# A change to a kernel

A Trainium2 kernel in Tile for eight cores. Each change is traced through the code before it is run; then its result is given, and at the end why.

## The inputs

From the reference program:

~~~python
kernel_name = 'mk_xattn_ffn_d2_seqx_r4_cdb3c2'
~~~

The reference program's inputs, by name, type and shape, before any split over the cores:

~~~text
x: bfloat16 [32, 128, 1024]
ctx_4096: bfloat16 [32, 128, 1024]
L0_ffn_W_base: bfloat16 [1024, 1024]
L0_ffn_b_base: bfloat16 [1024]
L0_ffn_W_router: bfloat16 [8, 1024]
L0_ffn_A_stack: bfloat16 [8, 16, 1024]
L0_ffn_B_stack: bfloat16 [8, 1024, 16]
L1_xattn_Wq: bfloat16 [128, 128]
L1_xattn_bq: bfloat16 [128]
L1_xattn_Wk: bfloat16 [128, 128]
L1_xattn_bk: bfloat16 [128]
L1_xattn_Wv: bfloat16 [128, 128]
L1_xattn_bv: bfloat16 [128]
L1_xattn_Wo: bfloat16 [128, 128]
L1_xattn_bo: bfloat16 [128]
L1_ffn_A: bfloat16 [4, 16, 1024]
L1_ffn_B: bfloat16 [4, 1024, 16]
L1_ffn_Wr: bfloat16 [4, 1024]
~~~

## The kernel

This version passes the check below.

~~~python
import numpy as np
import ml_dtypes
import concourse.bass as bass
import concourse.tile as tile
from concourse import mybir
from concourse.libnrt import PhysicalAddress, get_dma_mask_from_physical, logical_to_physical_core_id
F32 = mybir.dt.float32
BF = mybir.dt.bfloat16
ALU = mybir.AluOpType
ACT = mybir.ActivationFunctionType
AX = mybir.AxisListType
NB = 4
NBC = 2
NEG = -1.0e30
OFFSET = [0.0, 8.0, 28.0, 42.0]
def input_shard_spec():
    s = ("core_a", "core_b", "hbm")
    return {"x": (s, None, None), "ctx_4096": (s, None, None)}
def _dft_tables():
    l = np.arange(128)
    f, fi, h = np.arange(65), np.arange(1, 64), np.arange(64) + 0.5
    def c(ff):
        return np.cos(2 * np.pi * np.outer(ff, l) / 128)
    def s(ff):
        return -np.sin(2 * np.pi * np.outer(ff, l) / 128)
    def clamp(m):
        m = m.copy()
        m[:, 127] -= m.sum(1)
        return m
    w = np.full((65, 1), 2.0)
    w[0] = w[64] = 1.0
    g = np.vstack([w * c(f), 2 * s(fi)]) / 128
    go = 2 / 128 * np.vstack([c(h), s(h)])
    mb = np.vstack([c(f), c(fi)]).T
    mb[127, 0] += 128
    gc = g.copy()
    gc[0] = 0
    return [
        np.vstack([c(f), s(fi)]).T, np.vstack([s(f), c(fi)]).T,
        mb, np.vstack([s(f), -s(fi)]).T,
        clamp(np.vstack([c(h), c(h)])).T, clamp(np.vstack([s(h), -s(h)])).T,
        np.vstack([c(f), -s(fi)]).T, np.vstack([s(f), -c(fi)]).T,
        np.vstack([c(h), -s(h)]).T, np.vstack([s(h), -c(h)]).T,
        gc, 0.5 * g, 0.5 * go, np.eye(128),
    ]
def _tables():
    dft = np.concatenate(_dft_tables(), axis=1)
    p = np.arange(128)
    h, t = p // 16, p % 16
    sel = np.zeros((128, 16, 128))
    for i in range(16):
        sel[:, i, :] = (t[:, None] == i) & (h[:, None] == p[None, :] // 16)
    key = np.arange(32)
    mask = np.where((key[None] >= t[:, None]) & (key[None] <= t[:, None] + 15), 0.0, NEG)
    hm = ((h % 4)[:, None] == np.arange(4)[None]).astype(float)
    og = (p[:, None] // 32 == np.arange(4)[None]).astype(float)
    rest = np.concatenate([sel.reshape(128, -1), mask, hm, og], axis=1)
    return dft.astype(ml_dtypes.bfloat16), rest.astype(ml_dtypes.bfloat16)
def kernel(tc, ins, outs):
    nc = tc.nc
    out = outs[0]
    V, S, G, T = nc.vector, nc.scalar, nc.gpsimd, nc.tensor
    dft_np, rest_np = _tables()
    dft_d = nc.inline_tensor(dft_np, name="dft_tab")
    rest_d = nc.inline_tensor(rest_np, name="rest_tab")
    zero_d = nc.inline_tensor(np.zeros((128, 8192), ml_dtypes.bfloat16), name="zero_tab")
    from contextlib import ExitStack
    es = ExitStack()
    with es:
        cst = es.enter_context(tc.tile_pool(name="cst", bufs=1))
        psA_pool = es.enter_context(tc.tile_pool(name="psA", bufs=3, space=bass.MemoryType.PSUM))
        psB_pool = es.enter_context(tc.tile_pool(name="psB", bufs=2, space=bass.MemoryType.PSUM))
        sm = es.enter_context(tc.tile_pool(name="sm", bufs=3))
        def psA():
            return psA_pool.tile([128, 1024], F32, name="psA", tag="psA")
        def psB():
            return psB_pool.tile([128, 512], F32, name="psB", tag="psB")
        def psBb():
            return psB_pool.tile([128, 1024], BF, name="psBb", tag="psB")
        xs, cs = [], []
        dft = cst.tile([128, 14 * 128], BF, name="dft")
        rest = cst.tile([128, 2088], BF, name="rest")
        for b in range(NB):
            xb = cst.tile([128, 1024], BF, name=f"x{b}")
            cb = cst.tile([128, 1040], BF, name=f"c{b}")
            xs.append(xb)
            cs.append(cb)
        nc.sync.dma_start(out=xs[0][:], in_=ins["x"][0])
        nc.sync.dma_start(out=dft[:], in_=dft_d[:])
        nc.sync.dma_start(out=cs[0][:, 8:1032], in_=ins["ctx_4096"][0])
        nc.sync.dma_start(out=xs[1][:], in_=ins["x"][1])
        nc.sync.dma_start(out=cs[1][:, 8:1032], in_=ins["ctx_4096"][1])
        for b in range(NB):
            G.memset(cs[b][:, 0:8], 0.0)
            G.memset(cs[b][:, 1032:1040], 0.0)
        MA, MC, MB, MD, MBo, MDo, ME, MF, MEo, MFo, MG, MGe, MGo, ID = [
            dft[:, i * 128:(i + 1) * 128] for i in range(14)]
        NS = 2
        kps = [cst.tile([128, 1040], BF, name=f"kp{i}") for i in range(NS)]
        ptbd = [cst.tile([128, 16, 4, 128], BF, name=f"ptbd{i}") for i in range(NS)]
        vz = [cst.tile([128, 16, 8, 32], BF, name=f"vz{i}") for i in range(NS)]
        for i in range(NS):
            G.memset(kps[i][:, 0:8], 0.0)
            G.memset(kps[i][:, 1032:1040], 0.0)
        sums = {}
        recv = [nc.dram_tensor(f"recv_buf{b}", [8, 128, 1024], BF) for b in range(NB)]
        bqko = cst.tile([128, 4], BF, name="bqko")
        brow = cst.tile([1, 1024], BF, name="brow")
        bvraw = cst.tile([1, 128], BF, name="bvraw")
        ones = cst.tile([1, 128], BF, name="ones")
        mhalf = cst.tile([128, 1], F32, name="mhalf")
        V.memset(mhalf[:], -0.5)
        A0T = cst.tile([128, 8, 136], BF, name="A0T")
        WbT = cst.tile([128, 8, 1024], BF, name="WbT")
        B0T = cst.tile([128, 1024], BF, name="B0T")
        A1T = cst.tile([128, 8, 68], BF, name="A1T")
        B1T = cst.tile([64, 1024], BF, name="B1T")
        wT = cst.tile([128, 4, 128], BF, name="wT")
        bia = cst.tile([128, 3], F32, name="bia")
        vedge = cst.tile([1, 2, 4, 32], BF, name="vedge")
        hmf = cst.tile([128, 4], F32, name="hmf")
        wk = es.enter_context(tc.tile_pool(name="wk", bufs=2))
        A0raw = wk.tile([128, 1024], BF, name="A0raw", tag="q")
        A1raw = wk.tile([68, 1024], BF, name="A1raw", tag="q")
        W0raw = wk.tile([8, 1024], BF, name="W0raw", tag="P")
        B0raw = wk.tile([128, 8, 8, 16], BF, name="B0raw", tag="rex")
        B1raw = wk.tile([128, 8, 4, 16], BF, name="B1raw", tag="rex")
        wqkvo = wk.tile([128, 4, 128], BF, name="wqkvo", tag="o")
        Wbraw = ptbd[1][:].rearrange("p a b c -> p (a b c)").rearrange("p (n d) -> p n d", n=8)
        nc.sync.dma_start(out=A0raw[:], in_=ins["L0_ffn_A_stack"].rearrange("e r d -> (e r) d"))
        nc.sync.dma_start(out=W0raw[:], in_=ins["L0_ffn_W_router"][:, :])
        nc.sync.dma_start(out=Wbraw, in_=ins["L0_ffn_W_base"].rearrange("(n p) d -> p n d", p=128))
        nc.sync.dma_start(out=brow[:], in_=ins["L0_ffn_b_base"].rearrange("(a d) -> a d", a=1))
        for e in range(8):
            nc.sync.dma_start(out=B0raw[:, :, e, :], in_=ins["L0_ffn_B_stack"][e].rearrange("(n p) r -> p n r", p=128))
        nc.sync.dma_start(out=xs[2][:], in_=ins["x"][2])
        nc.sync.dma_start(out=cs[2][:, 8:1032], in_=ins["ctx_4096"][2])
        nc.sync.dma_start(out=rest[:], in_=rest_d[:])
        for i, n in enumerate(["q", "k", "v", "o"]):
            nc.sync.dma_start(out=wqkvo[:, i, :], in_=ins["L1_xattn_W" + n][:, :])
        for i, n in enumerate(["q", "k", "o", "v"]):
            nc.sync.dma_start(out=bqko[:, i:i + 1], in_=ins["L1_xattn_b" + n].rearrange("(d a) -> d a", a=1))
        nc.sync.dma_start(out=bvraw[:], in_=ins["L1_xattn_bv"].rearrange("(a d) -> a d", a=1))
        nc.sync.dma_start(out=A1raw[0:64, :], in_=ins["L1_ffn_A"].rearrange("e r d -> (e r) d"))
        nc.sync.dma_start(out=A1raw[64:68, :], in_=ins["L1_ffn_Wr"][:, :])
        for e in range(4):
            nc.sync.dma_start(out=B1raw[:, :, e, :], in_=ins["L1_ffn_B"][e].rearrange("(n p) r -> p n r", p=128))
        nc.sync.dma_start(out=xs[3][:], in_=ins["x"][3])
        nc.sync.dma_start(out=cs[3][:, 8:1032], in_=ins["ctx_4096"][3])
        def windows(t):
            a = t[:, 0:1024]
            return bass.AP(a.tensor, a.offset, [list(a.ap[0]), [16, 64], [1, 32]])
        V.memset(ones[:], 1.0)
        V.memset(vedge[:], 0.0)
        V.memset(vedge[:, 0, 0, 0:8], -1.0)
        V.memset(vedge[:, 1, 3, 24:32], -1.0)
        sel = rest[:, 0:2048].rearrange("p (t c) -> p t c", t=16)
        mask = rest[:, 2048:2080]
        og = rest[:, 2084:2088]
        def tr(ps, src, m):
            T.transpose(ps, src, ID[:m, :m])
        def weights():
            yield 1.0
            pst = psBb()
            for n in range(8):
                tr(pst[:, n * 128:(n + 1) * 128], A0raw[:, n * 128:(n + 1) * 128], 128)
            S.copy(A0T[:, :, 0:128], pst[:].rearrange("p (n c) -> p n c", n=8))
            yield 1.0
            pst = psBb()
            for n in range(8):
                tr(pst[:, n * 8:(n + 1) * 8], W0raw[:, n * 128:(n + 1) * 128], 8)
            S.copy(A0T[:, :, 128:136], pst[:, 0:64].rearrange("p (n c) -> p n c", n=8))
            for d in range(8):
                yield 1.0
                pst = psBb()
                for n in range(8):
                    tr(pst[:, n * 128:(n + 1) * 128], Wbraw[:, n, d * 128:(d + 1) * 128], 128)
                S.copy(WbT[:, d, :], pst[:])
            yield 1.0
            pst = psBb()
            for n in range(8):
                tr(pst[:, n * 128:(n + 1) * 128], B0raw[:, n, :, :].rearrange("p e r -> p (e r)"), 128)
            S.copy(B0T[:], pst[:])
            for i in range(NS):
                nc.sync.dma_start(out=vz[i][:].rearrange("p a b c -> p (a b c)"), in_=zero_d[:, 0:4096])
                nc.sync.dma_start(out=ptbd[i][:].rearrange("p a b c -> p (a b c)"), in_=zero_d[:, :])
            yield 1.0
            pst = psBb()
            for n in range(4):
                tr(pst[:, n * 128:(n + 1) * 128], wqkvo[:, n, :], 128)
            S.copy(wT[:], pst[:, 0:512].rearrange("p (n c) -> p n c", n=4))
            S.mul(bia[:, 0:1], bqko[:, 0:1], 0.25)
            S.copy(bia[:, 1:2], bqko[:, 1:2])
            V.tensor_copy(hmf[:], rest[:, 2080:2084])
            pso = psB()
            T.matmul(pso[:, 0:1], wT[:, 3, :], bqko[:, 3:4], start=True, stop=False)
            T.matmul(pso[:, 0:1], ID, bqko[:, 2:3], start=False, stop=True)
            V.tensor_copy(bia[:, 2:3], pso[:, 0:1])
            yield 1.0
            cm = sm.tile([128, 1], F32, name="cm")
            V.tensor_reduce(cm[0:68, :], A1raw[:], AX.X, ALU.add)
            V.tensor_scalar(cm[0:68, :], cm[0:68, :], 1.0 / 1024, None, ALU.mult)
            V.tensor_scalar(A1raw[:], A1raw[:], cm[0:68, 0:1], None, ALU.subtract)
            pst = psBb()
            for n in range(8):
                tr(pst[:, n * 68:(n + 1) * 68], A1raw[:, n * 128:(n + 1) * 128], 68)
            S.copy(A1T[:], pst[:, 0:544].rearrange("p (n c) -> p n c", n=8))
            yield 1.0
            pst = psBb()
            for n in range(8):
                tr(pst[0:64, n * 128:(n + 1) * 128], B1raw[:, n, :, :].rearrange("p e r -> p (e r)"), 128)
            S.copy(B1T[:], pst[0:64, :])
        def mm2(ps, lhsT, rhs, start, stop):
            for j in range(2):
                T.matmul(ps[:, j * 512:(j + 1) * 512], lhsT, rhs[:, j * 512:(j + 1) * 512], start=start, stop=stop)
        def layernorm(src, dst):
            st = sm.tile([128, 2, 6], F32, name="st")
            mv = sm.tile([128, 2], F32, name="mv")
            rs = sm.tile([128, 1], F32, name="rs")
            for j in range(2):
                V.bn_stats(out=st[:, j, :], in_=src[:, j * 512:(j + 1) * 512])
            V.bn_aggr(out=mv[:], in_=st[:])
            G.tensor_scalar(rs[:], mv[:, 1:2], 1e-5, None, ALU.add)
            G.tensor_tensor(rs[:], rs[:], mhalf[:], ALU.pow)
            V.tensor_scalar(dst, src, mv[:, 0:1], rs[:, 0:1], ALU.subtract, ALU.mult)
        def pool_stats(src, sx):
            sq = wk.tile([128, 1024], BF, name="sq", tag="xn")
            s2 = sm.tile([128, 1], F32, name="s2")
            mv = sm.tile([128, 1], F32, name="mv1")
            t = sm.tile([128, 1], F32, name="t1")
            rs = sm.tile([128, 1], F32, name="rs")
            S.activation(sq[:], src, ACT.Square, accum_out=s2[:])
            G.tensor_scalar(mv[:], sx, 1.0 / 1024, None, ALU.mult)
            G.tensor_scalar(t[:], mv[:], mv[:, 0:1], 1e-5, ALU.mult, ALU.subtract)
            G.tensor_scalar(t[:], s2[:], 1.0 / 1024, t[:, 0:1], ALU.mult, ALU.subtract)
            G.tensor_tensor(rs[:], t[:], mhalf[:], ALU.pow)
            return mv, rs
        def l0_attn(b):
            x, c = xs[b], cs[b][:, 8:1032]
            xn = wk.tile([128, 1024], BF, name="xn")
            layernorm(x[:], xn[:])
            yield 3.5
            sp = []
            for m in (MB, MD, MBo, MDo):
                p = psA()
                mm2(p, m, c, True, True)
                t = wk.tile([128, 1024], BF, name=f"sp{len(sp)}")
                S.copy(t[:], p[:])
                sp.append(t)
                yield 1.1
            Bt, Dt, Bo, Do = sp
            pr = []
            for m, t in ((MA, Bt), (MC, Dt)):
                p = psA()
                mm2(p, m, xn, True, True)
                q = wk.tile([128, 1024], BF, name=f"pr{len(pr)}", tag=f"pw{len(pr)}")
                V.tensor_tensor(q[:], p[:], t[:], ALU.mult)
                pr.append(q)
                yield 1.4
            cor = psA()
            for k in range(8):
                sl = slice(k * 128, (k + 1) * 128)
                T.matmul(cor[:, sl], pr[0][:, sl], MG, start=True, stop=False)
                T.matmul(cor[:, sl], pr[1][:, sl], MG, start=False, stop=True)
            top = sm.tile([128, 8, 8], F32, name="top")
            cr = wk.tile([128, 8, 128], F32, name="cr", bufs=1)
            v9 = sm.tile([128, 8], F32, name="v9")
            nv1 = sm.tile([128, 8], F32, name="nv1")
            ssum = sm.tile([128, 8], F32, name="ssum")
            rsum = sm.tile([128, 8], F32, name="rsum")
            e = wk.tile([128, 8, 128], BF, name="e", bufs=1)
            cs_ = wk.tile([128, 8, 128], F32, name="corS", bufs=1)
            S.copy(cs_[:], cor[:].rearrange("p (k t) -> p k t", k=8))
            w = wk.tile([128, 8, 128], BF, name="w")
            for k in range(8):
                V.max(out=top[:, k, :], in_=cs_[:, k, :])
            V.tensor_scalar(nv1[:], top[:, :, 0], -1.0, None, ALU.mult)
            yield 3.2
            for k in range(8):
                S.activation(e[:, k, :], cs_[:, k, :], ACT.Exp, bias=nv1[:, k:k + 1])
                V.match_replace(out=cr[:, k, :], in_to_replace=top[:, k, :], in_values=cs_[:, k, :], imm_value=-3.0e38)
            yield 2.0
            V.tensor_reduce(v9[:], cr[:], AX.X, ALU.max)
            for k in range(8):
                V.scalar_tensor_tensor(w[:, k, :], cs_[:, k, :], v9[:, k:k + 1], e[:, k, :], ALU.is_ge, ALU.mult, accum_out=ssum[:, k:k + 1])
            V.reciprocal(rsum[:], ssum[:])
            yield 3.5
            G.tensor_tensor(w[:], w[:], rsum[:].unsqueeze(2).broadcast_to([128, 8, 128]), ALU.mult)
            pt = psBb()
            for k in range(8):
                tr(pt[:, k * 128:(k + 1) * 128], w[:, k, :], 128)
            wt = wk.tile([128, 1024], BF, name="wt", tag="w")
            S.copy(wt[:], pt[:])
            yield 4.0
            prs = []
            for m, t in ((ME, Bt), (MF, Dt), (MEo, Bo), (MFo, Do)):
                p = psA()
                mm2(p, m, wt, True, True)
                q = wk.tile([128, 1024], BF, name=f"pw{len(prs)}")
                V.tensor_tensor(q[:], p[:], t[:], ALU.mult)
                prs.append(q)
                yield 1.2
            p = psA()
            mm2(p, ID, x, True, False)
            for i, m in enumerate((MGe, MGe, MGo, MGo)):
                mm2(p, m, prs[i], False, i == 3)
            S.copy(x[:], p[:])
            yield 4.0
        def transpose_x(xn):
            pt = psBb()
            for k in range(8):
                tr(pt[:, k * 128:(k + 1) * 128], xn[:, k * 128:(k + 1) * 128], 128)
            xT = wk.tile([128, 8, 128], BF, name="xT")
            S.copy(xT[:], pt[:].rearrange("p (n c) -> p n c", n=8))
            return xT
        def moe_gate(hl, E, scale, rs=None):
            nh = E * 16
            hs = sm.tile([128, nh + 8], F32, name=f"hs{E}")
            if E < 8:
                G.memset(hs[:, nh + E:nh + 8], NEG)
            S.copy(hs[:, 0:nh + E], hl[:, 0:nh + E])
            lg = hs[:, nh:nh + 8]
            t8 = sm.tile([128, 8], F32, name="t8")
            V.max(out=t8[:], in_=lg)
            nm = sm.tile([128, 1], F32, name="nm")
            ex = sm.tile([128, 8], F32, name="ex")
            if rs is None:
                V.tensor_scalar(nm[:], t8[:, 0:1], -1.0, None, ALU.mult)
                S.activation(ex[:], lg, ACT.Exp, bias=nm[:, 0:1])
            else:
                V.tensor_scalar(nm[:], t8[:, 0:1], rs[:, 0:1], -1.0, ALU.mult, ALU.mult)
                S.activation(ex[:], lg, ACT.Exp, bias=nm[:, 0:1], scale=rs[:, 0:1])
            g = sm.tile([128, 8], F32, name="g")
            gs = sm.tile([128, 1], F32, name="gs")
            V.scalar_tensor_tensor(g[:], lg, t8[:, 1:2], ex[:], ALU.is_ge, ALU.mult, accum_out=gs[:])
            gr = sm.tile([128, 1], F32, name="gr")
            V.reciprocal(gr[:], gs[:])
            if rs is not None:
                V.tensor_scalar(gr[:], gr[:], rs[:, 0:1], None, ALU.mult)
            V.tensor_scalar(g[:], g[:], gr[:, 0:1], scale, ALU.mult, ALU.mult)
            h = sm.tile([128, E, 16], BF, name=f"h{E}")
            V.tensor_tensor(h[:], hs[:, 0:nh].rearrange("p (e r) -> p e r", e=E), g[:, 0:E].unsqueeze(2).broadcast_to([128, E, 16]), ALU.mult)
            pt = psBb()
            tr(pt[0:nh, 0:128], h[:].rearrange("p e r -> p (e r)"), 128)
            hT = sm.tile([nh, 128], BF, name=f"hT{E}")
            V.tensor_copy(hT[:], pt[0:nh, 0:128])
            return hT
        def l0_ffn(b, x1):
            xn = wk.tile([128, 1024], BF, name="xn")
            layernorm(x1[:], xn[:])
            yield 3.5
            xT = transpose_x(xn)
            yield 1.8
            hl = psB()
            for k in range(8):
                T.matmul(hl[:, 0:136], xT[:, k, :], A0T[:, k, :], start=(k == 0), stop=(k == 7))
            hT = moe_gate(hl, 8, 2.0)
            yield 4.5
            p = psA()
            for k in range(8):
                mm2(p, xT[:, k, :], WbT[:, k, :], k == 0, False)
            mm2(p, ID, x1, False, False)
            mm2(p, ones[:], brow, False, False)
            mm2(p, hT[:], B0T, False, True)
            sx = sm.tile([128, 1], F32, name="sx", bufs=8)
            S.activation(x1[:], p[:], ACT.Identity, accum_out=sx[:])
            sums[b] = sx
            yield 5.5
        def l1_attn(b, x2):
            cpad = cs[b]
            vzb, ptb = vz[b % NS], ptbd[b % NS]
            kp = kps[b % NS]
            p = psA()
            mm2(p, wT[:, 1, :], cpad[:, 8:1032], True, True)
            S.activation(kp[:, 8:1032], p[:], ACT.Identity, bias=bia[:, 1:2])
            cw = wk.tile([128, 64, 32], BF, name="cw", tag="P")
            G.tensor_copy(cw[:], windows(cpad))
            yield 1.5
            for g in range(2):
                pv = psA()
                for i in range(8):
                    tl = g * 8 + i
                    o = pv[:, i * 128:(i + 1) * 128]
                    lh = cw[:, tl * 4:tl * 4 + 4, :].rearrange("p n k -> p (n k)")
                    edge = tl in (0, 15)
                    T.matmul(o, lh, wT[:, 2, :], start=True, stop=not edge)
                    if edge:
                        T.matmul(o, vedge[:, tl // 15].rearrange("p n k -> p (n k)"), bvraw[:], start=False, stop=True)
                pvr = pv[:].rearrange("p (i h two d) -> p i h two d", i=8, two=2, d=16)
                for par in range(2):
                    S.copy(vzb[:, g * 8:(g + 1) * 8, par::2, par * 16:par * 16 + 16], pvr[:, :, :, par, :])
                yield 2.0
            xn = wk.tile([128, 1024], BF, name="xn")
            mv, rs = pool_stats(x2[:], sums[b][:])
            V.tensor_scalar(xn[:], x2[:], mv[:, 0:1], rs[:, 0:1], ALU.subtract, ALU.mult)
            yield 3.5
            p = psA()
            mm2(p, wT[:, 0, :], xn, True, True)
            q = wk.tile([128, 1024], BF, name="q")
            S.activation(q[:], p[:], ACT.Identity, bias=bia[:, 0:1], scale=0.25)
            qb = wk.tile([128, 64, 4, 16], BF, name="qb")
            for h in range(4):
                V.tensor_scalar(qb[:, :, h, :], q[:].rearrange("p (n t) -> p n t", t=16), hmf[:, h:h + 1], None, ALU.mult)
            yield 3.5
            def qkblock(bl, hh):
                r = slice(64 * hh, 64 * hh + 64)
                return qb[r, bl, :, :].rearrange("p h t -> p (h t)"), kp[r, bl * 16:bl * 16 + 32]
            nm = sm.tile([128, 64], BF, name="nmx")
            E = wk.tile([128, 64, 32], BF, name="E", tag="P")
            for hf in range(2):
                p = psA()
                for j in range(2):
                    T.matmul(p[:, j * 512:(j + 1) * 512], ID, mask.unsqueeze(1).broadcast_to([128, 16, 32]), start=True, stop=False, skip_group_check=True)
                    for n in range(16):
                        for hh in range(2):
                            qq, kk = qkblock(hf * 32 + j * 16 + n, hh)
                            T.matmul(p[64 * hh:64 * hh + 64, j * 512 + n * 32:j * 512 + n * 32 + 32], qq, kk, start=False, stop=False, skip_group_check=True)
                V.tensor_reduce(nm[:, hf * 32:hf * 32 + 32], p[:].rearrange("p (n k) -> p n k", k=32), AX.X, ALU.max, negate=True)
                for j in range(2):
                    o = hf * 32 + j * 16
                    T.matmul(p[:, j * 512:(j + 1) * 512], ID, nm[:, o:o + 16].unsqueeze(2).broadcast_to([128, 16, 32]), start=False, stop=True, skip_group_check=True)
                S.activation(E[:, hf * 32:hf * 32 + 32, :], p[:].rearrange("p (n k) -> p n k", k=32), ACT.Exp)
                yield 4.0
            P = wk.tile([128, 16, 128], BF, name="P", tag="PT", bufs=1)
            for hf in range(2):
                pt = psBb()
                for i in range(8):
                    tl = hf * 8 + i
                    tr(pt[:, i * 128:(i + 1) * 128], E[:, tl * 4:tl * 4 + 4, :].rearrange("p n k -> p (n k)"), 128)
                tls = slice(hf * 8, hf * 8 + 8)
                S.copy(P[:, tls, :], pt[:].rearrange("p (i c) -> p i c", i=8))
                for g in range(4):
                    r = slice(32 * g, 32 * g + 32)
                    (V if g < 3 else G).tensor_copy(ptb[r, tls, g, :], P[r, tls, :])
                yield 1.5
            ss = sm.tile([128, 64], F32, name="ss")
            rsb = sm.tile([128, 64], BF, name="rsb")
            pss = psB()
            for tl in range(16):
                T.matmul(pss[:, tl * 4:tl * 4 + 4], P[:, tl, :], og, start=True, stop=True)
            V.reciprocal(ss[:], pss[:, 0:64])
            G.tensor_copy(rsb[:], ss[:])
            yield 3.0
            pe = psA()
            for t in range(16):
                T.matmul(pe[:, t * 64:(t + 1) * 64], sel[:, t, :], rsb[:], start=True, stop=True)
            rex = wk.tile([128, 64, 16], BF, name="rex")
            S.copy(rex[:], pe[:].rearrange("p (t n) -> p n t", t=16))
            yield 2.0
            pa = psA()
            for tl in range(16):
                for h in range(8):
                    T.matmul(pa[32 * (h // 2):32 * (h // 2) + 32, tl * 64:(tl + 1) * 64], vzb[:, tl, h, :], ptb[:, tl, :, h * 16:(h + 1) * 16],
                             start=(h % 2 == 0), stop=(h % 2 == 1), skip_group_check=True)
            at = wk.tile([128, 1024], BF, name="at", tag="q")
            V.tensor_tensor(at[:], pa[:], rex[:].rearrange("p n t -> p (n t)"), ALU.mult)
            yield 5.5
            p = psA()
            mm2(p, wT[:, 3, :], at, True, False)
            mm2(p, ID, x2, False, True)
            sx = sm.tile([128, 1], F32, name="sx", bufs=8)
            S.activation(x2[:], p[:], ACT.Identity, bias=bia[:, 2:3], accum_out=sx[:])
            sums[b] = sx
            yield 3.0
        def l1_ffn(b, x3, os):
            mv, rs = pool_stats(x3[:], sums[b][:])
            xT = transpose_x(x3)
            yield 2.0
            hl = psB()
            for k in range(8):
                T.matmul(hl[:, 0:68], xT[:, k, :], A1T[:, k, :], start=(k == 0), stop=(k == 7))
            hT = moe_gate(hl, 4, 4.0, rs)
            yield 4.5
            p = psA()
            mm2(p, ID, x3, True, False)
            mm2(p, hT[:], B1T, False, True)
            o = wk.tile([128, 1024], BF, name="o")
            S.copy(o[:], p[:])
            os[b] = o
            yield 2.0
        def route(arm, rank):
            src = arm.logical - arm.logical % 8 + rank
            me = logical_to_physical_core_id(src, arm.node_id_4, trn_type="TRN2")
            to = logical_to_physical_core_id(src - rank, arm.node_id_4, trn_type="TRN2")
            return PhysicalAddress.from_phys(to), get_dma_mask_from_physical(me, to)
        outv = out.rearrange("(r b) l d -> b r l d", b=NB)
        with tc.collective(replica_groups=[list(range(8))], shared_outs=[r[:] for r in recv], sems=6) as cc:
            os = {}
            finished = [False] * NB
            def batch(b):
                yield from l0_attn(b)
                yield from l0_ffn(b, xs[b])
                while b >= NS and not finished[b - NS]:
                    yield 1.0
                yield from l1_attn(b, xs[b])
                finished[b] = True
                yield from l1_ffn(b, xs[b], os)
                if b < NBC:
                    inc = cc.remote_dma_broadcast_einops(recv[b][:], os[b][:], remote_sem=cc.sems[b], repeat="R p f -> S R p f")
                    cc.wait_inc(cc.sems[b], inc, acquire=[recv[b][:]])
            live = [[OFFSET[b], b, batch(b)] for b in range(NB)]
            live.append([9.0, NB, weights()])
            while live:
                cur = min(live, key=lambda v: (v[0], v[1]))
                step = next(cur[2], None)
                if step is None:
                    live.remove(cur)
                else:
                    cur[0] += step
            pieces = [(2, 0, 64), (2, 64, 128), (3, 0, 64), (3, 64, 128)]
            for arm in tc.SwitchCoreId([mybir.EngineType.Pool, mybir.EngineType.SP], n=256):
                rank = arm.logical % 8
                if rank == 0:
                    total = sum(bin(route(arm, r)[1]).count("1") for r in range(1, 8))
                    for b in range(NBC):
                        nc.sync.dma_start(out=outv[b], in_=recv[b][:])
                    for k, (b, lo, hi) in enumerate(pieces):
                        if lo == 0:
                            nc.sync.dma_start(out=out[b], in_=os[b][:])
                        cc.wait_inc(cc.sems[NBC + k], total, acquire=[recv[b][:, lo:hi, :]])
                        nc.sync.dma_start(out=outv[b, 1:8, lo:hi, :], in_=recv[b][1:8, lo:hi, :])
                else:
                    dst, msk = route(arm, rank)
                    for k, (b, lo, hi) in enumerate(pieces):
                        cc.remote_dma(recv[b][rank, lo:hi, :], os[b][lo:hi, :], remote_sem=cc.sems[NBC + k], pid=dst.pnc, routing_id=dst.rid, dma_engine_mask=msk)
~~~

## The check

Each version is built for the chip and then run in the instruction-level simulator with its race detector on. The run must end, and the outputs must be finite and agree with the reference within bounds. A version can fail by a data race, a semaphore race, a deadlock, NaN or inf, wrong values, a read of memory that it has not written, or a refusal by the build. The simulator fills memory that was never written with NaN and refuses most reads of bytes that still belong to an earlier tile. Tile gives a tile its slot at its first write; tiles of one tag take their slots in the order in which the code first writes them, while other ready work may be reordered; a deadlock over slots is found when the kernel is built.

## Change 1, to the kernel above

~~~diff
--- before.py
+++ after.py
@@ -12,7 +12,7 @@
 NB = 4
 NBC = 2
 NEG = -1.0e30
-OFFSET = [0.0, 8.0, 28.0, 42.0]
+START = [0.0, 2.0, 20.0, 35.0]
 def input_shard_spec():
     s = ("core_a", "core_b", "hbm")
     return {"x": (s, None, None), "ctx_4096": (s, None, None)}
@@ -56,6 +56,69 @@
     og = (p[:, None] // 32 == np.arange(4)[None]).astype(float)
     rest = np.concatenate([sel.reshape(128, -1), mask, hm, og], axis=1)
     return dft.astype(ml_dtypes.bfloat16), rest.astype(ml_dtypes.bfloat16)
+GATE = [("P", 0.5), ("A", 0.2), ("D", 0.3), ("A", 0.3), ("D", 0.9), ("P", 0.1), ("D", 0.15)]
+STEPS = (
+    [([], [("D", 1.3), ("G", 0.9), ("D", 0.5)])]
+    + [([], [("P", 0.5), ("A", 0.9)])] * 4
+    + [([0, 1], [("P", 0.5), ("D", 1.15)]), ([0, 2], [("P", 0.5), ("D", 1.15)])]
+    + [([5, 6], [("P", 1.0), ("A", 0.9), ("D", 1.7)]), ([7], [("A", 1.0), ("D", 1.6), ("A", 1.4)]), ([8], [("D", 3.4)])]
+    + [([9], [("G", 1.85), ("P", 0.6), ("A", 0.9)])]
+    + [([10], [("P", 0.5), ("D", 1.15)])] * 4
+    + [([11, 12, 13, 14], [("P", 2.1), ("A", 0.9)])]
+    + [([15], [("D", 1.3), ("G", 0.9), ("D", 0.5)]), ([16], [("P", 0.5), ("A", 0.9)]), ([17], GATE), ([17], [("P", 5.0), ("A", 1.0)])]
+    + [([], [("P", 0.5), ("A", 1.0), ("G", 1.8)]), ([20], [("P", 0.9), ("A", 1.0)]), ([20], [("P", 0.9), ("A", 1.0)])]
+    + [([18, 19], [("A", 0.9), ("G", 1.4), ("D", 0.5)]), ([23], [("P", 0.5), ("A", 1.0), ("D", 1.6)])]
+    + [([24, 20], [("P", 1.8), ("D", 1.15), ("P", 0.5), ("A", 0.9)])] * 2
+    + [([25], [("P", 0.6), ("A", 0.9), ("D", 1.0)]), ([26], [("P", 0.6), ("A", 0.9), ("D", 1.0)])]
+    + [([28], [("P", 0.4), ("D", 0.2), ("G", 0.2)]), ([29], [("P", 0.6), ("A", 0.9)]), ([28, 22], [("P", 3.8), ("D", 1.15)])]
+    + [([30, 31], [("P", 1.0), ("A", 1.0)])]
+    + [([32], [("P", 0.6), ("A", 1.8)]), ([33], GATE), ([34], [("P", 1.0), ("A", 0.9)])]
+)
+LOCKS = {7: (9, "cor"), 27: (31, "pt")}
+def _order(nw):
+    free = dict.fromkeys("PADG", 0.0)
+    ends = [[] for _ in range(NB)]
+    held = {}
+    wt, wn, last = 9.0, 0, [0.0] * NB
+    seq = []
+    while True:
+        best = None
+        for b in range(NB):
+            k = len(ends[b])
+            if k == len(STEPS):
+                continue
+            if k == 20 and b >= 2 and len(ends[b - 2]) < 33:
+                continue
+            if k in LOCKS and held.get(LOCKS[k][1]) not in (None, b):
+                continue
+            t = max([START[b], last[b]] + [ends[b][d] for d in STEPS[k][0]])
+            t = max(t, free[STEPS[k][1][0][0]])
+            if best is None or (t, b) < best[:2]:
+                best = (t, b, k)
+        if wn < nw:
+            t = max(wt, free["P"])
+            if best is None or t < best[0]:
+                seq.append(NB)
+                wn += 1
+                free["P"] = t + 0.6
+                free["A"] = max(free["A"], t + 0.8) + 0.9
+                wt = t + 1.2
+                continue
+        if best is None:
+            return seq
+        t, b, k = best
+        if k in LOCKS:
+            held[LOCKS[k][1]] = b
+        last[b] = t
+        for e, d in STEPS[k][1]:
+            t = max(t, free[e]) + d
+            free[e] = t
+            t += 0.2
+        ends[b].append(t)
+        for a, (z, name) in LOCKS.items():
+            if k == z:
+                held[name] = None
+        seq.append(b)
 def kernel(tc, ins, outs):
     nc = tc.nc
     out = outs[0]
@@ -486,27 +549,20 @@
         outv = out.rearrange("(r b) l d -> b r l d", b=NB)
         with tc.collective(replica_groups=[list(range(8))], shared_outs=[r[:] for r in recv], sems=6) as cc:
             os = {}
-            finished = [False] * NB
             def batch(b):
                 yield from l0_attn(b)
                 yield from l0_ffn(b, xs[b])
-                while b >= NS and not finished[b - NS]:
-                    yield 1.0
                 yield from l1_attn(b, xs[b])
-                finished[b] = True
                 yield from l1_ffn(b, xs[b], os)
                 if b < NBC:
                     inc = cc.remote_dma_broadcast_einops(recv[b][:], os[b][:], remote_sem=cc.sems[b], repeat="R p f -> S R p f")
                     cc.wait_inc(cc.sems[b], inc, acquire=[recv[b][:]])
-            live = [[OFFSET[b], b, batch(b)] for b in range(NB)]
-            live.append([9.0, NB, weights()])
-            while live:
-                cur = min(live, key=lambda v: (v[0], v[1]))
-                step = next(cur[2], None)
-                if step is None:
-                    live.remove(cur)
-                else:
-                    cur[0] += step
+            gens = [batch(b) for b in range(NB)] + [weights()]
+            for st in _order(24):
+                next(gens[st], None)
+            for g in gens:
+                for _ in g:
+                    pass
             pieces = [(2, 0, 64), (2, 64, 128), (3, 0, 64), (3, 64, 128)]
             for arm in tc.SwitchCoreId([mybir.EngineType.Pool, mybir.EngineType.SP], n=256):
                 rank = arm.logical % 8
~~~

### Trace

1. The hunks, in order.
- `OFFSET = [0.0, 8.0, 28.0, 42.0]` becomes `START = [0.0, 2.0, 20.0, 35.0]`, the earliest model times of the four batches.
- New `GATE`, `STEPS`, `LOCKS` and `_order` are host Python. They return the order in which the generators are resumed. They touch no memory, but they fix the first-write order of every tag: `psA` (3 slots), `psB` (2), the `wk` tags (2 unless given) and the `sm` tags (3 unless given).
- The `finished` loop goes. `_order` holds step 20 of batch b until `len(ends[b - 2])` reaches 33.
- The driver becomes `for st in _order(24): next(gens[st], None)`, followed by a drain of every generator.

2. Do the indices of `STEPS` match the yields? `l0_attn` yields 1+4+2+1+1+1+1+4+1 = 16 times (steps 0-15). `l0_ffn` yields 4 times (16-19), `l1_attn` 1+2+1+1+2+2+1+1+1+1 = 13 (20-32) and `l1_ffn` 3 (33-35). The list has 1+4+2+3+1+4+1 = 16, then 4, 3, 2, 2, 2, 3, 1 and 3, giving 36. They match. `len(ends) >= 33` means that step 32 is out, so reuse of `vz` and `ptbd` keeps its order.

3. Do the locks cover the single-buffer tiles? `cs_` is written in step 7, `cr` and `e` in step 8, and step 9 reads them last. The lock "cor" spans 7 to 9. `P` (tag "PT") lives in 27-29 and its lock spans 27 to 31. Both hold. `LOCKS` names no other tag, so the two-slot tags of steps 0-19 rest on the model times alone.

4. Which two-slot tiles live long? `t = wk.tile([128, 1024], BF, name=f"sp{len(sp)}")` gives sp0 to sp3, one tag each, since all four are needed at once. They are written in steps 1-4. Their last reads are `V.tensor_tensor(q[:], p[:], t[:], ALU.mult)` in steps 11, 12, 13 and 14 for sp0, sp1, sp2 and sp3. Two batches may hold them. A third batch's sp tiles get their slots only after step 11 and its successors of one of the first two have run. The order has to be run by hand.

5. `_order`, first trips.
- b0 step 0 at t=0 leaves D at 3.1 and ends at 3.3. b0 steps 1-4 start at 0, 0.5, 1.0 and 1.5, leaving P at 2.0 and A at 4.3.
- b1 step 0 at 3.1 leaves D at 6.2 and ends at 6.4. b1 step 1 is at 3.1.
- b0 steps 5 and 6 are at 3.6 and 4.1, leaving D at 8.5; step 6 ends at 8.7.
- b1 steps 2-4 are at 4.6, 5.1 and 5.6, and its steps 5 and 6 at 6.4 and 6.9, leaving D at 10.8.
- b0 step 7 is at 8.7: P 9.7, A 10.8, D 12.7, end 12.9. It takes the lock "cor", so b1 step 7 is held back.
At this point b0 and b1 each hold sp0 to sp3.

6. `_order`, middle trips. Candidates are b0 step 8 (first engine A, dependency end 12.9) and the weights (P free at 9.7).
- Weights at 9.7: A = max(10.8, 10.5)+0.9 = 11.7, `wt` 10.9.
- At 10.9: A 12.6, `wt` 12.1.
- At 12.1: A = 12.9+0.9 = 13.8, `wt` 13.3.
- b0 step 8 is now max(12.9, 13.8) = 13.8, and the weights at 13.3 are earlier.
- At 13.3: A = 14.1+0.9 = 15.0, `wt` 14.5.

7. Does b0 step 8 ever catch up? Each weights trip at t sets A to t+1.7 and `wt` to t+1.2, so step 8 stays 0.5 behind. Trips follow at 14.5, 15.7, 16.9, 18.1 and 19.3. After the ninth, A = 21.0, P = 19.9 and `wt` = 20.5. `nw` is 24, so the supply has not ended.

8. Batch 2 becomes a candidate with `START[2]` = 20.0. D is free at 12.7, so its step 0 is at 20.0, before the weights (20.5) and b0 step 8 (21.0). It is emitted. Its steps 1-4 have dependency list `[]`:
- step 1 at 20.0: P 20.5, A 21.9;
- step 2 at 20.5, a tie with the weights, which need `t < best[0]`: P 21.0, A 22.8;
- step 3 at 21.0: A 23.7;
- step 4 at 21.5: A 24.6.
b0 step 8 moves from 21.0 to 21.9, 22.8, 23.7 and 24.6 and is never the earliest. A rounding difference at the tie would insert at most weights trips, which push step 8 further. Thus b2 steps 1-4 enter the program before b0 step 8, and far before b0 step 11. b1 has not passed step 6.

9. Can the slots absorb that? b2 step 1 is `p = psA()`, `mm2(p, m, c, True, True)`, `S.copy(t[:], p[:])`. The matmuls can take a `psA` slot. The copy's first write to sp0 needs a slot, and both belong to b0 and b1. Each is released only after its own batch's step 11. So this `psA` slot cannot be evacuated until b0 or b1 executes step 11. Likewise b2 step 2 waits for a step 12, and b2 step 3 for a step 13.

10. Can reordering rescue b0 step 11? b0 steps 8, 9 and 10 use `psB` and SBUF tiles, so they can run. Step 11 starts with `p = psA()`. Tiles of one tag are first written in code order, so this tile follows the b2 tiles of steps 1, 2, 3 and 4. Those of steps 1-3 occupy all three slots of `psA` (`bufs=3`), and the fourth queues. b1 step 7's `cor = psA()` also stands behind them. Earlier `psA` tiles (b0 and b1 steps 1-6, b0's `cor`) do drain, which only hands the slots to b2. The cycle is: b2 copy into sp0 → release of an sp0 by a step 11 → a `psA` slot → the b2 copies. A fourth `psA` slot would not exist in PSUM either: 3 × 2 banks plus 2 for `psB` is all 8 banks.

11. Did the old driver avoid this? Its b2 step 1 was at 28+3.5 = 31.5. b0's four product steps started at 3.5+4.4+2.8+3.2+2+3.5+4 = 23.4 and the last at 27.0, so sp slots were free. The new model lets that separation collapse through the weights' claim on A.

12. Remaining places. The `remote_dma_broadcast_einops` of b0 and b1 is after the 36th yield, so it now comes in the drain, after the writes of `o` for b2 and b3 (tag "o", 2 slots). The broadcast needs only `os[0]`, so other ready work could free the slot. How the collective call is ordered is not in the printed lines. Weights precede uses: nine trips are out before b0 step 8, and their starvation of step 8 continues, so `A0T`, `WbT` and `B0T` are written ahead of steps 18 and 19. The extra resumes up to 24 fall on an exhausted generator and do nothing because of the `None` default.

13. Weighing. The slot cycle of step 10 is fixed by the order that `_order` returns and does not depend on timing in the scheduler. It is met while the kernel is built, before any simulation. The late broadcasts are only a possible second concern. The forecast is a deadlock over slots, between the sp tags and `psA`.

Verdict before the run: it deadlocks (chance of passing: 4 in 100).

### Result

The version deadlocked.

~~~text
concourse.bass_interp.DeadlockException: Deadlock detected!
Tile hs4_3056 (needed by I-3057, InstMemset from kernel.py::383) is waiting for a slot of tag 'hs4' (without tag= or offset=, a tile's tag is its name) of pool 'sm' (bufs=3); all of that tag's slots are held by hs4_1631, hs4_2534, hs4_2624.
Tile sp0_411 (needed by I-412, InstTensorCopy from kernel.py::311) is waiting for a slot of tag 'sp0' (without tag= or offset=, a tile's tag is its name) of pool 'wk' (bufs=2); all of that tag's slots are held by sp0_215, sp0_245.
Tile sp1_416 (needed by I-417, InstTensorCopy from kernel.py::311) is waiting for a slot of tag 'sp1' (without tag= or offset=, a tile's tag is its name) of pool 'wk' (bufs=2); all of that tag's slots are held by sp1_220, sp1_260.
Tile psA_423 (needed by I-424, InstMatmult from kernel.py::278) is waiting for a slot of tag 'psA' (without tag= or offset=, a tile's tag is its name) of pool 'psA' (bufs=3); all of that tag's slots are held by psA_408, psA_413, psA_418.
Tile sp2_421 (needed by I-422, InstTensorCopy from kernel.py::311) is waiting for a slot of tag 'sp2' (without tag= or offset=, a tile's tag is its name) of pool 'wk' (bufs=2); all of that tag's slots are held by sp2_225, sp2_265.
If the tiles on a line above must be live at the same time, raise bufs= for their tag or give some of them another tag.
Core 0, ins I-425, InstMatmult from kernel.py::278 deadlocked waiting for instruction I-424, InstMatmult from kernel.py::278 to start in instruction I-425
Core 0, ins I-427, InstTensorCopy from kernel.py::311 deadlocked waiting for instruction I-425, InstMatmult from kernel.py::278 to complete in instruction I-427
Core 0, ins I-427, InstTensorCopy from kernel.py::311 deadlocked waiting for instruction I-424, InstMatmult from kernel.py::278 to complete in instruction I-427
Core 0, ins I-449, InstMatmult from kernel.py::278 deadlocked waiting for instruction I-424, InstMatmult from kernel.py::278 to start in instruction I-449
[cut]
~~~

## Trying a fix

Step 10 of the trace found it. sp0_411, sp1_416 and sp2_421 are batch 2's copies; psA_408, psA_413 and psA_418 are their unevacuated sources, and psA_423 is the queued fourth. The hs4_3056 line is likely downstream; the message is cut. `_order` must hold batch 2 back, and the sends must precede later `o` tiles.

~~~diff
--- before.py
+++ after.py
@@ -88,5 +88,5 @@
             if k == len(STEPS):
                 continue
-            if k == 20 and b >= 2 and len(ends[b - 2]) < 33:
+            if k == 0 and b >= 2 and len(ends[b - 2]) < len(STEPS):
                 continue
             if k in LOCKS and held.get(LOCKS[k][1]) not in (None, b):
@@ -541,5 +541,4 @@
             S.copy(o[:], p[:])
             os[b] = o
-            yield 2.0
         def route(arm, rank):
             src = arm.logical - arm.logical % 8 + rank
~~~

At most two batches are now open in code order. Each holds at most one live tile of every two-slot tag, `xn` and `xT` included, and the locks cover single slots, so no cycle should remain. Without the last yield, step 35 also issues the broadcast, so `o` slots have their reader before batch 2 writes. No space is added. The weights still precede step 8. The moved sends are the main risk, though they follow their copy as in the passing version. Chance of passing: 90 in 100.

The patched version passed the check.

The run confirms that the slot cycle is gone; the patched version was not run on a chip. It cures the fault but adds more order than needed: batch 2 waits for all 36 steps of batch 0, and batch 3 for those of batch 1, so that overlap in the model is lost. By the code, holding step 1 until batch `b - 2` has passed step 14, with the old hold on step 20 kept, would break this cycle too; that was not run. "the sends must precede later `o` tiles" is not shown: no message names `o`, the printed send reads just its own `os[b]`, and no run tested that hunk alone.

## Why change 1 failed

The deciding rule, that tiles of one tag are first written in code order, is stated with the check. Batch 0's step 11 is the last reader of its sp0, yet its own `psA` tile stands in code behind batch 2's, so it cannot overtake them. `OFFSET` protected the first kernel: batch 2's step 1 came at 31.5, after batch 0's step 14 at 27.0. `START` and the modelled load on ACT keep no such distance, and `LOCKS` names no sp tag.

On a chip. The build stops while the instructions are being ordered, so no program exists and nothing reaches a chip.

The trace in hindsight. The forecast was right. Steps 6-8 produced the order and steps 9-10 closed the cycle. The recount confirms 36 steps, nine weights trips before batch 2, ACT free at 21.0 and then 24.6, and 23.4 and 27.0 for the old products. The trace did not foresee the `hs4` line, which is likely a follower: its `G.memset` has no input, and four batches share three slots. Step 12 left the late broadcasts of batches 0 and 1 open; the patched version moves them into step 35, so its pass does not say whether the late place was safe.

To carry over. When a host-side model replaces fixed offsets in ordering generator steps, run it by hand to each moment when one more batch enters, and check every tag with fewer slots than open batches against any shared tag of which the last reader of a held tile still needs a slot.
